# Peak-score PSUM split into two one-bank tiles, combined attention bias built on the PE, per-batch bias offsets spread over the run, and retimed lookahead, shifts and opening loads

A Trainium2 kernel in Tile, reviewed for correctness before it was run.

## The reference

~~~python
import numpy as np
import jax
import jax.numpy as jnp
def _softmax(x, axis=-1):
    return jax.nn.softmax(x, axis=axis)
def _gelu(x):
    return jax.nn.gelu(x, approximate=True)
def _silu(x):
    return jax.nn.silu(x)
def _sigmoid(x):
    return jax.nn.sigmoid(x)
def _layernorm(x, axis=-1, eps=1e-05):
    m = jnp.mean(x, axis=axis, keepdims=True)
    v = jnp.var(x, axis=axis, keepdims=True)
    return (x - m) / jnp.sqrt(v + eps)
def _scatter_add(tgt, idx, src, axis=0):
    return tgt.at[idx].add(src)
def _segment_sum(src, seg, n):
    return jax.ops.segment_sum(src, seg, n)
kernel_name = 'mk_prb_d1_jaxref_r8_bfec6f'
def setup_inputs(seed: int=0):
    np.random.seed(seed)
    _w = jnp.asarray
    def _L0_attn_setup():
        import jax, jax.numpy as jnp
        import numpy as np
        HEAD_NUM = 16
        NEG_BIG = 1000000.0
        key = jax.random.key(seed)
        ks = jax.random.split(key, 5)
        E = 128
        B, S = (1, 512)
        x = jax.random.normal(ks[0], (B, S, E), dtype=jnp.float32)
        W1 = jax.random.normal(ks[1], (E, 3 * E), dtype=jnp.float32) * (1.0 / np.sqrt(E))
        b1 = jax.random.normal(ks[2], (3 * E,), dtype=jnp.float32) * 0.02
        Wp = jax.random.normal(ks[3], (E, E), dtype=jnp.float32) * (1.0 / np.sqrt(E))
        bp = jax.random.normal(ks[4], (E,), dtype=jnp.float32) * 0.02
        return {'x': x, 'W1': W1, 'b1': b1, 'Wp': Wp, 'bp': bp}
    _L0_attn_in = _L0_attn_setup()
    def _L0_ffn_setup():
        import jax, jax.numpy as jnp
        import numpy as np
        TOP_K = 2
        def _ffn(x, gw, uw, dw):
            return jax.nn.silu(x @ gw.T) * (x @ uw.T) @ dw.T
        key = jax.random.key(seed)
        ks = jax.random.split(key, 8)
        w = lambda k, shape: jax.random.normal(k, shape, jnp.float32) * 0.02
        return dict(x=jax.random.normal(ks[0], (4, 256, 128), jnp.float32), gate_w=w(ks[1], (8, 128)), expert_gate=w(ks[2], (8, 352, 128)), expert_up=w(ks[3], (8, 352, 128)), expert_down=w(ks[4], (8, 128, 352)), shared_gate=w(ks[5], (352, 128)), shared_up=w(ks[6], (352, 128)), shared_down=w(ks[7], (128, 352)))
    _L0_ffn_in = _L0_ffn_setup()
    _d = {'L0_attn_x': _L0_attn_in['x'], 'L0_attn_W1': _L0_attn_in['W1'], 'L0_attn_b1': _L0_attn_in['b1'], 'L0_attn_Wp': _L0_attn_in['Wp'], 'L0_attn_bp': _L0_attn_in['bp'], 'L0_ffn_gate_w': _L0_ffn_in['gate_w'], 'L0_ffn_expert_gate': _L0_ffn_in['expert_gate'], 'L0_ffn_expert_up': _L0_ffn_in['expert_up'], 'L0_ffn_expert_down': _L0_ffn_in['expert_down'], 'L0_ffn_shared_gate': _L0_ffn_in['shared_gate'], 'L0_ffn_shared_up': _L0_ffn_in['shared_up'], 'L0_ffn_shared_down': _L0_ffn_in['shared_down']}
    _x0 = _d['L0_attn_x']
    _d['L0_attn_x'] = jax.random.normal(jax.random.fold_in(jax.random.key(seed), 1), (8, 512, 128), dtype=_x0.dtype)
    del _x0
    return _d
def reference(L0_attn_x, L0_attn_W1, L0_attn_b1, L0_attn_Wp, L0_attn_bp, L0_ffn_gate_w, L0_ffn_expert_gate, L0_ffn_expert_up, L0_ffn_expert_down, L0_ffn_shared_gate, L0_ffn_shared_up, L0_ffn_shared_down):
    def _L0_attn_ref(x, W1, b1, Wp, bp):
        import jax, jax.numpy as jnp
        import numpy as np
        HEAD_NUM = 16
        NEG_BIG = 1000000.0
        B, S, E = x.shape
        H = HEAD_NUM
        d = E // H
        dk = jnp.asarray(d, x.dtype) ** 0.5
        h = x @ W1 + b1
        h = jnp.swapaxes(h.reshape(B, S, H, 3 * d), 1, 2)
        q, k, v = (h[..., :d], h[..., d:2 * d], h[..., 2 * d:])
        w = jnp.einsum('bhqd,bhkd->bhqk', q, k) / dk
        mask = jnp.tril(jnp.ones((S, S), dtype=x.dtype))
        w = jax.nn.softmax(w * mask - (1.0 - mask) * NEG_BIG, axis=-1)
        a = jnp.einsum('bhqk,bhkd->bhqd', w, v)
        a = jnp.swapaxes(a, 1, 2).reshape(B, S, E)
        return a @ Wp + bp
    def _L0_ffn_ref(x, gate_w, expert_gate, expert_up, expert_down, shared_gate, shared_up, shared_down):
        import jax, jax.numpy as jnp
        import numpy as np
        TOP_K = 2
        def _ffn(x, gw, uw, dw):
            return jax.nn.silu(x @ gw.T) * (x @ uw.T) @ dw.T
        B, S, H = x.shape
        xf = x.reshape(-1, H)
        T = xf.shape[0]
        E = expert_gate.shape[0]
        shared = _ffn(xf, shared_gate, shared_up, shared_down)
        logits = xf @ gate_w.T
        probs = jax.nn.softmax(logits, axis=-1)
        topw, topi = jax.lax.top_k(probs, TOP_K)
        topw = topw / (topw.sum(-1, keepdims=True) + 1e-20)
        comb = jnp.zeros((T, E), xf.dtype).at[jnp.arange(T)[:, None], topi].add(topw)
        def body(acc, ws):
            gw, uw, dw, wcol = ws
            return (acc + _ffn(xf, gw, uw, dw) * wcol[:, None], None)
        routed, _ = jax.lax.scan(body, jnp.zeros_like(xf), (expert_gate, expert_up, expert_down, comb.T))
        return (shared + routed).reshape(B, S, H)
    x = L0_attn_x
    xn = _layernorm(x, axis=-1)
    x = x + _L0_attn_ref(xn, L0_attn_W1, L0_attn_b1, L0_attn_Wp, L0_attn_bp) + _L0_ffn_ref(xn, L0_ffn_gate_w, L0_ffn_expert_gate, L0_ffn_expert_up, L0_ffn_expert_down, L0_ffn_shared_gate, L0_ffn_shared_up, L0_ffn_shared_down)
    return x
_drawn_inputs = setup_inputs
def setup_inputs(seed=0):
    import zlib
    import numpy as np
    out = dict(_drawn_inputs(seed))
    spreads = {}
    factors = {'L0_attn_b1': 17.328,
     'L0_attn_bp': 15.961,
     'L0_ffn_gate_w': 8.0,
     'L0_ffn_expert_gate': 8.0,
     'L0_ffn_expert_up': 8.0,
     'L0_ffn_expert_down': 8.0,
     'L0_ffn_shared_gate': 5.959,
     'L0_ffn_shared_up': 5.908,
     'L0_ffn_shared_down': 5.937}
    for name, (base, spread) in spreads.items():
        noise = np.random.default_rng([zlib.crc32(name.encode()), seed]).standard_normal(out[name].shape)
        drawn = base * np.exp(spread * noise) if base else spread * noise
        out[name] = jnp.asarray(drawn.astype(out[name].dtype))
    for name, factor in factors.items():
        out[name] = (out[name] * factor).astype(out[name].dtype)
    return out
~~~

## The kernel before

This version passed the check below.

Parts that the change does not touch are left out, as marked.

~~~python
import struct
from contextlib import ExitStack
from functools import partial
import concourse.bass as bass
import concourse.tile as tile
from concourse import mybir
from concourse.bass import ds, ts
from concourse.masks import make_identity
from concourse._compat import with_exitstack
F32 = mybir.dt.float32
I32 = mybir.dt.int32
BF16 = mybir.dt.bfloat16
AF = mybir.ActivationFunctionType
ALU = mybir.AluOpType
AX = mybir.AxisListType
PSUM = bass.MemoryType.PSUM
PE = mybir.EngineType.PE
SP = mybir.EngineType.SP
DVE = mybir.EngineType.DVE
ACT = mybir.EngineType.Activation
DRAM = bass.MemoryType.DRAM
SYNC = mybir.DependencyInfo(mybir.DependencyClass.Sync, mybir.DependencyReason.DATA)
P = 128
B, S, E = 8, 512, 128
H, D = 16, 8
NC = S // P
NT = B * NC
NG = H // 4
HH = H // 2
NU = 3
NV = 2
FIRST = 7
MORE = (0, 9, 12, 15)
GATES = 32
EARLY = 10
NE = 8
FF = 352
NF = 3
FP = NF * P
TOPK = 2
NP = TOPK * NT * P
BLK = P
MB = 2
PAIR = MB * BLK
NB = (NP // BLK + NE - 1 + MB - 1) // MB * MB
BUSY = 33
WIPED = 12
AT_ONCE = 2
LAG = 3
EPS = 1e-5
MASKED = -1e30
LEAST = -3e38
PAIR_OF_ONES = struct.unpack("<f", b"\x80\x3f\x80\x3f")[0]
QK = 9 * D
@with_exitstack
def attn_moe_kernel(
    ctx: ExitStack,
    tc: tile.TileContext,
    x: bass.AP,
# ... lines 60 to 67 left out
    gate_w: bass.AP,
    w_exp: bass.AP,
    out: bass.AP,
):
    nc = tc.nc
    const = ctx.enter_context(tc.tile_pool(name="const", bufs=1))
    ctx.enter_context(tc.manual_schedule(engines={PE, DVE, ACT, SP}))
    eps_sb = const.tile([P, 1], F32, name="eps_sb")
    nc.vector.memset(eps_sb, EPS)
    x_sb = const.tile([P, NT, E], F32, name="x_sb")
    w1q_sb = const.tile([E, P], F32, name="w1q_sb")
    w1k_sb = const.tile([E, P], F32, name="w1k_sb")
    bq_sb = const.tile([P, 1], F32, name="bq_sb")
    bk_sb = const.tile([P, 1], F32, name="bk_sb")
    w1v_sb = const.tile([E, H * D], F32, name="w1v_sb")
    bv_sb = const.tile([P, 1], F32, name="bv_sb")
    gate_sb = const.tile([E, GATES], F32, name="gate_sb")
    ws_sb = const.tile([P, 3 * FP], F32, name="ws_sb")
    wp_sb = const.tile([E, E], F32, name="wp_sb")
    bp_sb = const.tile([P, E], F32, name="bp_sb")
    def load_x(b):
        nc.sync.dma_start(x_sb[:, ts(b, NC), :], x[b].rearrange("(c p) e -> p c e", p=P))
    root = const.tile([P, 1], F32, name="root")
    nc.scalar.activation(root, eps_sb, AF.Sqrt)
    load_x(0)
    nc.sync.dma_start(w1q_sb, w1q)
    nc.sync.dma_start(w1k_sb, w1k)
    nc.scalar.dma_start(gate_sb, gate_w)
    nc.scalar.dma_start(bq_sb, bq)
    nc.scalar.dma_start(bk_sb, bk)
    nc.scalar.dma_start(w1v_sb, w1v)
    load_x(1)
    nc.scalar.dma_start(bv_sb, bv)
    for b in range(2, B):
        load_x(b)
    ident = const.tile([P, P], F32, name="ident")
    make_identity(nc, ident)
    v_ext = []
    for i in range(NV):
        t = const.tile([P, NC, H, 32], F32, name=f"v_ext{i}")
        v_ext.append(t)
    qs, ks = [], []
    for i in range(NU):
        q = const.tile([P, HH, S], BF16, name=f"qs{i}")
        k = const.tile([P, HH, S], BF16, name=f"ks{i}")
        qs.append(q)
        ks.append(k)
    def ones_below(k):
        nc.gpsimd.memset(k[64:96].rearrange("p h s -> p (h s)").bitcast(F32), PAIR_OF_ONES)
    ones_below(ks[0])
    for t in v_ext:
        nc.gpsimd.memset(t, 0.0)
        nc.gpsimd.memset(t[:, :, :, D : D + 1], 1.0)
    mask_q = const.tile([P, P], BF16, name="mask_q")
    mask_k = const.tile([P, P], BF16, name="mask_k")
    for m, sign in ((mask_q, 1), (mask_k, -1)):
        nc.gpsimd.memset(m, 0.0)
        nc.gpsimd.affine_select(
            out=m, in_=m, pattern=[[-sign, P]], compare_op=ALU.is_ge, fill=MASKED,
            base=0, channel_multiplier=sign,
        )
    ident16 = const.tile([P, P], BF16, name="ident16")
    nc.scalar.copy(ident16, ident)
    ones16 = const.tile([P, P], BF16, name="ones16")
    nc.gpsimd.memset(ones16, 1.0)
    before = const.tile([P, P], BF16, name="before")
    nc.gpsimd.affine_select(
        out=before, in_=ones16, pattern=[[1, P]], compare_op=ALU.is_gt, fill=0.0,
        base=0, channel_multiplier=-1,
    )
    count_i = const.tile([P, NB], I32, name="count_i")
    nc.gpsimd.iota(count_i, pattern=[[1, NB]], base=0, channel_multiplier=0)
    rank = const.tile([P, NE], F32, name="rank")
    for e in range(NE):
        nc.vector.memset(rank[:, e : e + 1], float(NE - e))
    upto = const.tile([P, NE, NE], F32, name="upto")
    nc.gpsimd.memset(upto, 1.0)
    nc.gpsimd.affine_select(
        out=upto, in_=upto, pattern=[[1, NE], [-1, NE]], compare_op=ALU.is_ge, fill=0.0,
        base=0, channel_multiplier=0,
    )
    peaks = const.tile([P, 4, 17], F32, name="peaks")
    nc.vector.memset(peaks, LEAST)
    xnT = const.tile([E, NT * P], F32, name="xnT")
    rows_attT = const.tile([P, NT * P], F32, name="rows_attT")
    rows = rows_attT.rearrange("p (t e) -> p t e", e=E)
    attT = rows_attT
    weight = const.tile([P, TOPK, NT], F32, name="weight")
    slot = const.tile([P, TOPK, NT], I32, name="slot")
    expert = const.tile([P, NB], I32, name="expert")
    dram1 = ctx.enter_context(tc.tile_pool(name="dram1", bufs=1, space=DRAM))
    slots = dram1.tile([NB * BLK, E], F32, name="slots")
    results = dram1.tile([NB * BLK, E], F32, name="results")
    def pool(name, bufs, **kw):
        return ctx.enter_context(tc.tile_pool(name=name, bufs=bufs, **kw))
# ... lines 163 to 173 left out
    def misc(shape, name, dtype=F32):
        return mi_ps.tile(shape, dtype, tag="mi", name=name)
    a_sb, in_dram, parts_of, first_dram = {}, {}, {}, []
    def project_qk(b, i):
        if i == 0:
            p_new = qk.tile([P, 2, 3, S], BF16, name="parts")
            r_new = qk.tile([P, 2, S], F32, name="rest")
# ... lines 181 to 199 left out
    def store_part(i, p):
        if i == 0 and p == 0:
            dq = dram.tile([3, D * H, S], BF16, name="dq")
            dk = dram.tile([5, D * H, S], BF16, name="dk")
            first_dram.extend((dq, dk))
            in_dram[0] = tuple(t.rearrange("p (d h) s -> (p d) h s", h=H) for t in first_dram)
        for q in (p, p + 3):
            if q < (3, 5)[i]:
                nc.sync.dma_start(first_dram[i][q], parts_of[0][0][:, i, p])
    def store_qk(b, i):
        parts, _ = parts_of[b]
        if i == 0:
            dq = dram.tile([3, D * H, S], BF16, name="dq")
            nc.sync.dma_start(dq.rearrange("p m s -> m p s"), parts[:, 0])
            in_dram[b] = (dq.rearrange("p (d h) s -> (p d) h s", h=H),)
        else:
            dk = dram.tile([5, D * H, S], BF16, name="dk")
            nc.sync.dma_start(dk[:3].rearrange("p m s -> m p s"), parts[:, 1])
            nc.sync.dma_start(dk[3:].rearrange("p m s -> m p s"), parts[:, 1, :2])
            in_dram[b] += (dk.rearrange("p (d h) s -> (p d) h s", h=H),)
    def project_v(b):
        ps = misc([P, NC, H, D], "v_ps")
        for c in range(NC):
            nc.tensor.matmul(
                ps[:, c].rearrange("p h d -> p (h d)"),
                lhsT=xnT[:, ts(b * NC + c, P)], rhs=w1v_sb, start=True, stop=True,
            )
        nc.scalar.copy(v_ext[b % NV][:, :, :, :D], ps)
    def fetch(u, h0=0, h1=HH):
        b, half = divmod(u, 2)
        heads = slice(half * HH + h0, half * HH + h1)
        rows_q, rows_k = in_dram[b]
        for r in range(3):
            nc.sync.dma_start(qs[u % NU][24 * r : 24 * r + 24, h0:h1], rows_q[:, heads])
        for r in range(3):
            d = nc.sync.dma_start(
                ks[u % NU][24 * r : 24 * r + 24, h0:h1], rows_k[8 * r : 8 * r + 24, heads]
            )
        return d.ins
    def rows_of(n, jj):
        u, h = n // 2 % NU, n % 2 * 4 + jj
        return qs[u][:, h, :], ks[u][:, h, :]
    TILES = [("wide", 0), ("wide", 2), ("mixed", 0), ("mixed", 2), ("half", 0)]
    NTILES = len(TILES)
    def fill(n, kind, j, bare):
        ps = w_ps.tile([P, 2, S], F32, name="scT")
        def part(out_, jj, width):
            q, k = rows_of(n, jj)
            i = NC - width // P
            nc.tensor.matmul(
                out_, lhsT=k[: QK + 3, ts(i, P)], rhs=q[: QK + 3, i * P :], start=True, stop=bare
            )
            if not bare:
                nc.tensor.matmul(out_[:, :P], lhsT=ident16, rhs=mask_k, start=False, stop=True)
        for t in range(2):
            if kind == "half":
                for u in range(2):
                    part(ps[:, t, ts(u, 2 * P)], 2 * t + u, 2 * P)
                continue
            at_ = 0
            for w in (S,) if kind == "wide" else (3 * P, P):
                part(ps[:, t, at_ : at_ + w], j + t, w)
                at_ += w
        return ps
    AT = (3, 0, 1, 2)
    peak_ps = m_ps.tile([P, 2, S], F32, name="sc")
    ahead = []
    def prepare(n, i):
        if i < 4:
            nc.scalar.copy(
                peak_ps[:, 1].rearrange("p (b k) -> p b k", k=P),
                mask_q.unsqueeze(1).to_broadcast([P, NC, P]),
            )
        ahead.append(i)
    def peak_scores(n, i):
        ready_ = bool(ahead)
        ahead.clear()
        ps = peak_ps
        def part(out_, jj, c, keys, start, stop=True):
            q, k = rows_of(n, jj)
            nc.tensor.matmul(
                out_, lhsT=q[:QK, ts(c, P)], rhs=k[:QK, keys], start=start, stop=stop,
                skip_group_check=True,
            )
        if i == 4:
            for jj in range(4):
                t, u = divmod(jj, 2)
                part(ps[:, t, ts(u, 2 * P)], jj, 2, slice(0, 2 * P), u == 0)
            return ps
        for b, c in enumerate(AT):
            part(ps[:, 1, ts(b, P)], i, c, ts(c, P), not ready_ and b == 0, ready_)
        if not ready_:
            nc.tensor.matmul(
                ps[:, 1].rearrange("p (b k) -> p b k", k=P), lhsT=ident16,
                rhs=mask_q.unsqueeze(1).to_broadcast([P, NC, P]), start=False, stop=True,
                skip_group_check=True,
            )
        part(ps[:, 0, :P], i, 1, slice(0, P), True)
        part(ps[:, 0, P:], i, 3, slice(0, 3 * P), True)
        return ps
    def maxima(n, i, between):
        ps = peak_scores(n, i)
        between()
        if i < 4:
            for t in (1, 0):
                nc.vector.tensor_reduce(
                    peaks[:, i, 8 + 4 * t : 12 + 4 * t],
                    ps[:, t].rearrange("p (b k) -> p b k", k=P), AX.X, ALU.max,
                )
            return
        nc.vector.tensor_reduce(
            peaks[:, :, 16], ps.rearrange("p t (u k) -> p (t u) k", u=2), AX.X, ALU.max
        )
    def shift_parts(n):
        top = at.tile([P, 4, NC], F32, name="row_max")
        nc.vector.tensor_reduce(top[:, :, 3], peaks[:, :, 9:13], AX.X, ALU.max)
        nc.vector.tensor_tensor(top[:, :, :3], peaks[:, :, 0:17:8], peaks[:, :, 13:16], ALU.max)
        m = top.rearrange("p j c -> p (j c)")
        parts = at.tile([P, 3, 16], BF16, name="m_parts")
        rest = at.tile([P, 16], F32, name="m_rest")
        nc.vector.scalar_tensor_tensor(parts[:, 0], m, -2.0, m, ALU.mult, ALU.add)
        nc.vector.scalar_tensor_tensor(rest, m, -1.0, parts[:, 0], ALU.mult, ALU.subtract)
        nc.vector.scalar_tensor_tensor(parts[:, 1], rest, 2.0, rest, ALU.mult, ALU.subtract)
        nc.vector.tensor_tensor(parts[:, 2], rest, parts[:, 1], ALU.subtract)
        return parts
    def shift(n, parts):
        ps = misc([48, P], "mT_ps", BF16)
        nc.tensor.transpose(ps, parts.rearrange("p r m -> p (r m)"), ident16)
        mT = at.tile([48, P], BF16, name="mT")
        nc.vector.tensor_copy(mT, ps)
        return partial(put_shift, n, mT)
    def put_shift(n, mT):
        for r in range(3):
            d = nc.sync.dma_start(
                qs[n // 2 % NU][QK + r : QK + r + 1, ts(n % 2, 4), :].rearrange(
                    "o h (c s) -> o (h c) s", s=P
                ),
                mT[ts(r, 16)],
            )
        return d.ins
    def weigh(n, kind, j, on_pool):
        ps = fill(n, kind, j, on_pool)
        pT = pr.tile([P, 2, S], F32, name="pT")
        nc.scalar.activation(pT, ps, AF.Exp, scale=D**-0.5)
        if on_pool:
            if kind == "half":
                diagonals = [pT.rearrange("p t (u k) -> p (t u) k", u=2)[:, :, :P]]
            else:
                diagonals = [pT[:, :, :P]] + ([pT[:, :, 3 * P :]] if kind == "mixed" else [])
            with tc.issue_after(sent[-1]):
                for d in diagonals:
                    nc.gpsimd.affine_select(
                        out=d, in_=d, pattern=[[0, d.shape[1]], [1, P]], compare_op=ALU.is_ge,
                        fill=0.0, base=0, channel_multiplier=-1,
                    )
        return pT
    def attend(n, tiles, av):
        b, g = divmod(n, NG)
        def add(jj, c, weights):
            nc.tensor.matmul(
                av[32 * jj : 32 * jj + 32, c * P :], lhsT=v_ext[b % NV][:, c, 4 * g + jj, :],
                rhs=weights, start=(c == 0), stop=(c == NC - 1), skip_group_check=True,
            )
        heads = [(j + t, pT[:, t]) for _, j, pT in reversed(tiles) for t in range(2)]
        kind = tiles[0][0]
        if kind == "wide":
            for jj, w in heads:
                add(jj, 0, w)
        elif kind == "mixed":
            for jj, w in heads:
                add(jj, 1, w[:, : 3 * P])
            for jj, w in heads:
                add(jj, 3, w[:, 3 * P :])
        else:
            for t, w in heads:
                for u in range(2):
                    add(2 * t + u, 2, w[:, ts(u, 2 * P)])
    group_sums = {}
    def evacuate(n, av):
        o_sb = at.tile([P, S], F32, name="o_sb")
        nc.scalar.copy(o_sb, av)
        group_sums[n] = o_sb
    def divide(n):
        b, g = divmod(n, NG)
        o_sb = group_sums.pop(n)
        ot = misc([P, NC, 4, 32], "ot")
        for c in range(NC):
            nc.tensor.transpose(ot[:, c].rearrange("p j s -> p (j s)"), o_sb[:, ts(c, P)], ident)
        rden = at.tile([P, NC, 4, 1], F32, name="rden")
        nc.vector.reciprocal(rden, ot[:, :, :, D : D + 1])
        if g == 0:
            a_new = at.tile([P, NC, E], F32, name="a_new")
            a_sb[b] = a_new
        nc.vector.tensor_tensor(
            a_sb[b][:, :, ts(g, 4 * D)].rearrange("p c (j d) -> p c j d", d=D),
            ot[:, :, :, :D], rden.to_broadcast([P, NC, 4, D]), ALU.mult,
        )
    def turn(b):
        ps = misc([E, S], "aT_ps")
        for c in range(NC):
            nc.tensor.transpose(ps[:, ts(c, P)], a_sb[b][:, c, :], ident)
        nc.scalar.copy(attT[:, ts(b, S)], ps)
    def whole_bias():
        columns = ln.tile([P, P], F32, name="bv_columns", bufs=1)
        nc.vector.tensor_scalar(columns, ident, 0.0, bv_sb, ALU.mult, ALU.add)
        ps = misc([P, E], "bias_ps")
        nc.tensor.matmul(ps, lhsT=columns, rhs=wp_sb, start=True, stop=True)
        nc.vector.tensor_tensor(bp_sb, ps, bp_sb, ALU.add)
    def offset(b):
        xb = x_sb[:, ts(b, NC), :]
        nc.gpsimd.tensor_tensor(xb, xb, bp_sb.unsqueeze(1).to_broadcast([P, NC, E]), ALU.add)
    def join(b):
        ps = misc([P, NC, E], "p_ps")
        for c in range(NC):
            nc.tensor.matmul(
                ps[:, c], lhsT=attT[:, ts(b * NC + c, P)], rhs=wp_sb, start=True, stop=True
            )
        xb = x_sb[:, ts(b, NC), :]
        nc.vector.tensor_tensor(xb, ps, xb, ALU.add)
    stream = [("shared", j) for j in range(EARLY)]
    stream += [("routed", j) for j in range(NB // MB)]
    stream += [("shared", j) for j in range(EARLY, NT // MB)]
    weights, held, turned, hidden = {}, {}, {}, {}
    later_pools = {}
    sent, stored = [], []
    def load_weights(k, c):
        if k >= len(stream) or stream[k][0] == "shared":
            return
        j = MB * stream[k][1] + c
        e = nc.sync.value_load(expert[0:1, j : j + 1], min_val=0, max_val=NE - 1)
        w = later_pools["wexp"].tile([P, 3 * FP], F32, name="w")
        nc.sync.dma_start(w, w_exp[ds(e, 1)].rearrange("o p f -> p (o f)"))
        weights.setdefault(k, []).append(w)
    def load_slots(k):
        if k >= len(stream) or stream[k][0] == "shared":
            return
        j = stream[k][1]
        s = later_pools["inp"].tile([P, MB, E], F32, name="s")
        own = k < EARLY + 3
        with tc.issue_after(sent[-1]):
            d = (nc.gpsimd if own else nc.sync).dma_start(
                s, slots[ts(j, PAIR)].rearrange("(c p) e -> p c e", p=P)
            )
        for i in sent:
            tc.add_manual_dep(d.ins, i.name, SYNC, reason="any pair may be in this block")
        held[k] = s
    def turn_slots(k):
        kind, j = stream[k]
        if kind == "shared":
            turned[k] = [ws_sb], xnT[:, ts(j, PAIR)]
            return
        s = held.pop(k)
        ps = misc([E, PAIR], "s_ps")
        for c in range(MB):
            nc.tensor.transpose(ps[:, ts(c, P)], s[:, c, :], ident)
        sT = later_pools["inp"].tile([E, PAIR], F32, name="sT")
        nc.scalar.copy(sT, ps)
        turned[k] = weights[k], sT
    def chunk(k, f):
        w, sT = turned[k]
        if f == 0:
            h_new = hid.tile([P, NF, PAIR], F32, name="h")
            hidden[k] = h_new
        h = hidden[k]
        gu = gu_ps.tile([P, 2, PAIR], F32, tag="gu", name="gu")
        for i in range(2):
            for c in range(len(w)):
                part = ts(c, PAIR // len(w))
                nc.tensor.matmul(
                    gu[:, i, part], lhsT=w[c][:, ds(i * FP + f * P, P)], rhs=sT[:, part],
                    start=True, stop=True,
                )
        th = res.tile([P, PAIR], F32, name="th")
# ... lines 473 to 476 left out
    def down(k, c):
# ... lines 478 to 486 left out
        if kind == "routed":
            if c == 0:
                o_new = res.tile([P, MB, E], F32, name="o")
# ... lines 490 to 501 left out
    def experts():
        turn_slots(0)
        turn_slots(1)
        for k in range(len(stream)):
# ... lines 506 to 510 left out
            if k >= EARLY:
                load_slots(k + 3)
            yield partial(chunk, k, 1), (
                ([partial(down, k - 1, 1)] if k else [])
                + ([partial(turn_slots, k + 1)] if last else [])
            )
            load_weights(k + 2, 0)
            if last:
                load_slots(k + 3)
            yield partial(chunk, k, 2), (
                [partial(turn_slots, k + 2)] if k + 2 < len(stream) and k + 2 != EARLY else []
            )
            load_weights(k + 2, 1)
        yield None, [partial(down, len(stream) - 1, c) for c in range(MB)]
    def send(i, t):
        d = nc.gpsimd.indirect_dma_start(
            slots, bass.IndirectOffsetOnAxis(ap=slot[:, i, t : t + 1], axis=0), rows[:, t, :], None,
        )
        if sent:
            tc.declare_no_dep(d.ins, group="sends", reason="no two pairs share a slot")
        tc.add_to_no_dep_group("sends", d.ins)
        sent.append(d.ins)
    got = {}
    def collect(t, i):
        r = later_pools["got"].tile([P, E], F32, name="r")
        nc.gpsimd.indirect_dma_start(
            r, None, results, bass.IndirectOffsetOnAxis(ap=slot[:, i, t : t + 1], axis=0)
        )
        got[t, i] = r
    def add_up(t, i):
        nc.vector.scalar_tensor_tensor(
            x_sb[:, t, :], got.pop((t, i)), weight[:, i, t : t + 1], x_sb[:, t, :],
            ALU.mult, ALU.add,
        )
    def store(b):
        nc.sync.dma_start(out[b].rearrange("(c p) e -> p c e", p=P), x_sb[:, ts(b, NC), :])
    beside = experts()
    aside = []
    late = []
    total_steps = B * NG * NTILES
    ready = {}
    def due(step, f):
        ready.setdefault(step, []).append(f)
    looked = []
    def look(step, between=lambda: None):
        t = len(looked)
        if t >= total_steps:
            return lambda: None
        looked.append(step)
        n, i = divmod(t, NTILES)
        maxima(n, i, between)
        if i < NTILES - 1:
            return lambda: None
        if n == 0:
            return partial(shift_parts, n)
        return lambda: due(step + 2, partial(shift, n, shift_parts(n)))
    def side(step, most):
        for f in ready.pop(step, []):
            then(step, f())
        for _ in range(most):
            if aside:
                aside.pop(0)()
    first = {}
    def then(step, more):
        if more is not None:
            first.setdefault(step + 1, []).append(more)
    def begin(step):
        for f in first.pop(step, []):
            f()
    def extra():
        do, more = next(beside, (None, []))
        if do is not None:
            do()
        aside.extend(more)
    early = ExitStack()
    ro = early.enter_context(tc.tile_pool(name="router", bufs=1))
    none = ro.tile([P, NT + 1, NE], BF16, name="none")
    nc.vector.memset(none, 0.0)
    ln = early.enter_context(tc.tile_pool(name="ln", bufs=3))
    count = ro.tile([P, NB], F32, name="count")
    nc.gpsimd.tensor_copy(count, count_i)
    logits = ro.tile([P, NT, NE], F32, name="logits")
    zeros = ro.tile([P, WIPED * E], F32, name="zeros")
    nc.gpsimd.memset(zeros, 0.0)
    mv = ro.tile([P, NT, 2], F32, name="mv")
    rstd = ro.tile([P, NT], F32, name="rstd")
    less = ro.tile([P, NT], F32, name="less")
    def clear(k0, k1, behind):
        for k in range(k0, k1):
            d = nc.gpsimd.dma_start(
                slots[k * WIPED * P : (k + 1) * WIPED * P].rearrange("(p c) e -> p (c e)", p=P),
                zeros,
            )
            tc.add_manual_dep(d.ins, behind.name, SYNC, reason="the queues are theirs till then")
    def measure(t0, t1):
        for t in range(t0, t1):
            stats = ln.tile([P, 6], F32, name="stats")
            nc.vector.bn_stats(stats, x_sb[:, t, :])
            nc.vector.bn_aggr(mv[:, t, :], stats)
    def measure_many(t0, t1):
        k = t1 - t0
        half = ro.tile([P, k, 6], F32, name=f"halves{t0}")
        for t in range(t0, t1):
            nc.vector.bn_stats(half[:, t - t0], x_sb[:, t, :])
        diff = ro.tile([P, k], F32, name=f"diff{t0}")
        both = ro.tile([P, k], F32, name=f"both_halves{t0}")
        nc.vector.tensor_tensor(diff, half[:, :, 1], half[:, :, 4], ALU.subtract)
        nc.vector.tensor_tensor(both, half[:, :, 2], half[:, :, 5], ALU.add)
        nc.vector.scalar_tensor_tensor(diff, diff, 0.25, diff, ALU.mult, ALU.mult)
        nc.vector.scalar_tensor_tensor(
            mv[:, t0:t1, 1], both, 1.0 / E, diff, ALU.mult, ALU.add
        )
        nc.vector.tensor_tensor(mv[:, t0:t1, 0], half[:, :, 1], half[:, :, 4], ALU.add)
    def scale(b0, b1, mean=1.0):
        these = slice(b0 * NC, b1 * NC)
        std = ln.tile([P, (b1 - b0) * NC], F32, name=f"std{b0}", bufs=1)
# ... lines 627 to 655 left out
    def gates(b0):
# ... lines 657 to 662 left out
        lgT = ln.tile([P, S], F32, name="lgT", bufs=1)
# ... lines 664 to 676 left out
    def warm(k):
        ps = gu_ps.tile([P, NT * NE], F32, tag="gu", name="warm_ps")
# ... lines 679 to 683 left out
    def route():
        rank_b = rank.unsqueeze(1).to_broadcast([P, NT, NE])
        lmax = ro.tile([P, NT], F32, name="lmax")
# ... lines 687 to 689 left out
        for i in range(TOPK):
            if i:
                rest = ro.tile([P, NT, NE], F32, name="rest")
                nc.vector.scalar_tensor_tensor(rest, hots[0], MASKED, logits, ALU.mult, ALU.add)
                left = rest
                top = ro.tile([P, NT], F32, name=f"top{i}")
# ... lines 696 to 698 left out
            cand = ro.tile([P, NT, NE], F32, name=f"cand{i}")
# ... lines 700 to 703 left out
            first = ro.tile([P, NT], F32, name=f"first{i}")
            nc.vector.tensor_reduce(first, cand, AX.X, ALU.max)
            hot = ro.tile([P, NT, NE], F32, name=f"hot{i}")
            nc.vector.tensor_tensor(hot, cand, spread(first), ALU.is_equal)
            hots.append(hot)
        both = ro.tile([P, NT + 1, NE], BF16, name="both")
# ... lines 710 to 723 left out
        total = ro.tile([P, NE], F32, name="total")
        nc.vector.tensor_copy(total, total_ps)
        most = NT * P // BLK
        full_at = ro.tile([P, most], F32, name="full_at")
        nc.vector.tensor_scalar_mul(full_at, count[:, :most], float(BLK))
        over = ro.tile([P, NE, most], F32, name="over")
# ... lines 730 to 733 left out
        blocks = ro.tile([P, NE], F32, name="blocks")
        nc.vector.tensor_reduce(blocks, over, AX.X, ALU.add)
        sums = ro.tile([P, NE, NE], F32, name="sums")
# ... lines 737 to 739 left out
        ends = ro.tile([P, NE], F32, name="ends")
        nc.vector.tensor_reduce(ends, sums, AX.X, ALU.add)
        starts = ro.tile([P, NE], F32, name="starts")
        nc.vector.tensor_tensor(starts, ends, blocks, ALU.subtract)
        where = ro.tile([P, NT, NE], F32, name="where")
# ... lines 745 to 749 left out
        for i in range(TOPK):
            own = ro.tile([P, NT, NE], F32, name=f"own{i}")
            nc.vector.tensor_tensor(own, where, hots[i], ALU.mult)
            own_sum = ro.tile([P, NT], F32, name=f"own_sum{i}")
# ... lines 754 to 759 left out
        done = ro.tile([P, NB, NE], F32, name="done")
# ... lines 761 to 764 left out
        which = ro.tile([P, NB], F32, name="which")
# ... lines 766 to 768 left out
        prob = ro.tile([P, NT, NE], F32, name="prob")
        nc.vector.tensor_tensor(prob, logits, spread(lmax), ALU.subtract)
        nc.scalar.activation(prob, prob, AF.Exp)
        psum = ro.tile([P, NT], F32, name="psum")
        nc.vector.tensor_reduce(psum, prob, AX.X, ALU.add)
        nc.vector.reciprocal(psum, psum)
        chosen = []
        for i in range(TOPK):
            p_ = ro.tile([P, NT], F32, name=f"p{i}")
            nc.vector.tensor_tensor(p_, tops[i], lmax, ALU.subtract)
            nc.scalar.activation(p_, p_, AF.Exp)
            nc.vector.tensor_tensor(p_, p_, psum, ALU.mult)
            chosen.append(p_)
        wsum = ro.tile([P, NT], F32, name="wsum")
        nc.vector.scalar_tensor_tensor(
            wsum, chosen[0], 1e-20, chosen[1], ALU.add, ALU.add
        )
        nc.vector.reciprocal(wsum, wsum)
        for i in range(TOPK):
            nc.vector.scalar_tensor_tensor(
                weight[:, i], chosen[i], 0.5, wsum, ALU.mult, ALU.mult
            )
    routing = route()
    done_routing = []
    def some_routing():
        if not done_routing and next(routing, "end") == "end":
            done_routing.append(True)
            early.close()
            later_pools["wexp"] = pool("wexp", 3 * MB)
# ... lines 798 to 809 left out
    for p in (1, 2):
        for i in range(2):
            parts, rest = parts_of[0]
            if p == 1:
                nc.scalar.copy(parts[:, i, 1, :], rest[:, i, :])
            else:
                nc.vector.tensor_tensor(
                    parts[:, i, 2, :], rest[:, i, :], parts[:, i, 1, :], ALU.subtract
                )
            store_part(i, p)
    for k in ks[1:]:
        ones_below(k)
    norm_rows(1)
    norm_rows(2)
    warm(20)
    norm_turn(1)
    measure_many(3 * NC, 5 * NC)
    fetch(0, 0, 4)
    fetch(0, 4, HH)
    all_there = fetch(1)
    nc.sync.dma_start(ws_sb, w_exp[NE])
    nc.sync.dma_start(wp_sb, wp)
    nc.sync.dma_start(bp_sb, bp.to_broadcast([P, E]))
    scale(3, 5, 0.5)
    norm_turn(2)
    norm_rows(3)
    norm_rows(4)
    project_v(0)
    measure_many(5 * NC, NT)
    warm(6)
    norm_turn(3)
    scale(5, B, 0.5)
    warm(4)
    norm_turn(4)
    warm(6)
    for b in range(5, B):
        norm_rows(b)
    clear(0, AT_ONCE, all_there)
    gathers = [(t, i) for t in range(NT) for i in range(TOPK)]
    first_step, routed_from, routed_to = -2, 33, 122
    chunks = {}
    for a, z, k in (
        (first_step, routed_from, NF * EARLY),
        (routed_from, routed_to, NF * (NB // MB)),
        (routed_to, total_steps - 2, NF * (NT // MB - EARLY)),
    ):
        for m in range(z - a):
# ... lines 857 to 859 left out
    for s_ in early_steps:
        chunks[s_] = 0 if s_ in light else 1
    last_shift = total_steps - FIRST
    def some_chunks(step, last):
        for _ in range(max(chunks.get(step, 0) - 1, 0) if last else min(chunks.get(step, 0), 1)):
            extra()
    for t in range(FIRST):
        step = t - FIRST
        begin(step)
        if t == NTILES:
            def onward():
                clear(AT_ONCE, NB // WIPED, shift(0, parts_then)())
            look(step, onward)
        else:
            parts_then = look(step)()
        if t == 0:
            gates(0)
        if t == 1:
            gates_by_token(0)
        if t in (1, 2, 3):
            norm_turn(4 + t)
        if t == 4:
            nc.scalar.activation(root, eps_sb, AF.Tanh)
            warm(6)
        if t == 5:
            gates(4)
        if t == 6:
            gates_by_token(4)
            whole_bias()
            for b in range(B):
                offset(b)
        if step >= first_step:
            some_chunks(step, False)
        side(step, 2)
    for b in range(1, B):
        at_ = 20 * (b - 1) - 2 if b > 1 else 4
        due(at_, partial(project_qk, b, 0))
        due(at_ + 1, partial(split_qk, b, 0))
        due(at_ + 1, partial(project_qk, b, 1))
        due(at_ + 2, partial(split_qk, b, 1))
        due(at_ + 3, partial(project_v, b))
    fetches = {20 * b + 4: 2 * b + 2 for b in range(1, B - 1)}
    fetches.update({20 * b + 14: 2 * b + 3 for b in range(B - 1)})
    fetches[8] = 2
    for n in range(B * NG):
        b, g = divmod(n, NG)
        waiting = []
        for i, (kind, j) in enumerate(TILES):
            step = n * NTILES + i
            begin(step)
            if step in fetches:
                fetch(fetches[step])
            on_pool = step >= BUSY and len(stored) < NB // MB
            waiting.append((kind, j, weigh(n, kind, j, on_pool)))
            parts_then = look(step)
            some_chunks(step, False)
            if step in light:
                warm(5)
            parts_then()
            if step not in MORE and len(looked) < total_steps:
                prepare(*divmod(len(looked), NTILES))
            some_routing()
# ... lines 922 to 924 left out
            if i == 1:
                av = av_ps.tile([P, S], F32, name="av")
            if i in (1, 3, 4):
                late = [partial(attend, n, waiting, av)]
                waiting = []
            side(step, 2)
            some_chunks(step, True)
            if step in MORE:
                look(step)()
                prepare(*divmod(len(looked), NTILES))
            if len(stored) == NB // MB:
                for _ in range(2 + (step % 3 == 0)):
                    if gathers:
                        t, i_ = gathers.pop(0)
                        collect(t, i_)
                        due(step + LAG, partial(add_up, t, i_))
                        if i_ and t % NC == NC - 1 and t < MB * EARLY:
                            due(max(step + LAG + 1, last_shift), partial(store, t // NC))
        late.append(partial(evacuate, n, av))
        due(step + 2, partial(divide, n))
        if g == NG - 1:
            due(step + 3, partial(turn, b))
            due(step + 4, partial(join, b))
    for f in late:
        f()
    while aside or beside is not None:
        do, more = next(beside, (None, []))
        if do is None and not more and not aside:
            break
        if do is not None:
            do()
        aside.extend(more)
# ... lines 957 to 959 left out
    for step in sorted(ready):
        for f in ready[step]:
            more = f()
            if more is not None:
                more()
    while gathers:
# ... lines 966 to 969 left out
_OUT = (B, S, E)
def _lay_out(inp):
# ... lines 972 to 975 left out
    def by_dim(v):
        return np.swapaxes(v, -1, -2).reshape(*v.shape[:-2], D * H)
    def experts(name):
        return np.concatenate([a[f"L0_ffn_expert_{name}"], a[f"L0_ffn_shared_{name}"][None]], axis=0)
    pad = ((0, 0), (0, 0), (0, FP - FF))
    w_gate = np.pad(experts("gate").transpose(0, 2, 1), pad)
# ... lines 982 to 984 left out
    arrays = {
# ... lines 986 to 994 left out
        "gate_w": np.pad(a["L0_ffn_gate_w"].T, ((0, 0), (0, GATES - NE))),
        "w_exp": np.concatenate([w_gate, w_up, w_down], axis=2),
    }
    return {f"in_{k}_dram": np.ascontiguousarray(v) for k, v in arrays.items()}
def kernel(**inputs):
    import concourse.bacc as bacc
    from concourse.bass_utils import run_bass_kernel_spmd
    nc = bacc.Bacc("TRN2", target_bir_lowering=False, num_devices=1)
    arrays = _lay_out(inputs)
    args = [
        nc.dram_tensor(k, v.shape, mybir.dt.from_np(v.dtype), kind="ExternalInput").ap()
        for k, v in arrays.items()
    ]
    args.append(nc.dram_tensor("out_0_dram", _OUT, F32, kind="ExternalOutput").ap())
# ... lines 1009 to 1013 left out
~~~

## The change

The change takes work off the start of the kernel and off the Vector engine. The row-maximum scores get two separate one-bank PSUM tiles, and the `i == 4` reduction is split into one per bank, so each bank can be refilled as soon as its own reduction is done. The combined output bias is accumulated on the PE into a new `bias_sb`. It is then added to the residual one batch at a time on GpSimd instead of for all eight batches in the prologue. The second unit's fetch, the first shifts and the extra lookahead steps are retimed so that the first exponentials start sooner.

~~~diff
--- before.py
+++ after.py
@@ -29,9 +29,9 @@
 HH = H // 2
 NU = 3
 NV = 2
 FIRST = 7
-MORE = (0, 9, 12, 15)
+MORE = (0, 12, 18, 24)
 GATES = 32
 EARLY = 10
 NE = 8
 FF = 352
@@ -84,8 +84,9 @@
     gate_sb = const.tile([E, GATES], F32, name="gate_sb")
     ws_sb = const.tile([P, 3 * FP], F32, name="ws_sb")
     wp_sb = const.tile([E, E], F32, name="wp_sb")
     bp_sb = const.tile([P, E], F32, name="bp_sb")
+    bias_sb = const.tile([P, E], F32, name="bias_sb")
     def load_x(b):
         nc.sync.dma_start(x_sb[:, ts(b, NC), :], x[b].rearrange("(c p) e -> p c e", p=P))
     root = const.tile([P, 1], F32, name="root")
     nc.scalar.activation(root, eps_sb, AF.Sqrt)
@@ -261,21 +262,22 @@
                 part(ps[:, t, at_ : at_ + w], j + t, w)
                 at_ += w
         return ps
     AT = (3, 0, 1, 2)
-    peak_ps = m_ps.tile([P, 2, S], F32, name="sc")
+    left_ps = m_ps.tile([P, S], F32, name="sc_left")
+    diag_ps = m_ps.tile([P, S], F32, name="sc_diag")
+    banks = (left_ps, diag_ps)
     ahead = []
     def prepare(n, i):
         if i < 4:
             nc.scalar.copy(
-                peak_ps[:, 1].rearrange("p (b k) -> p b k", k=P),
+                diag_ps.rearrange("p (b k) -> p b k", k=P),
                 mask_q.unsqueeze(1).to_broadcast([P, NC, P]),
             )
         ahead.append(i)
     def peak_scores(n, i):
         ready_ = bool(ahead)
         ahead.clear()
-        ps = peak_ps
         def part(out_, jj, c, keys, start, stop=True):
             q, k = rows_of(n, jj)
             nc.tensor.matmul(
                 out_, lhsT=q[:QK, ts(c, P)], rhs=k[:QK, keys], start=start, stop=stop,
@@ -283,34 +285,36 @@
             )
         if i == 4:
             for jj in range(4):
                 t, u = divmod(jj, 2)
-                part(ps[:, t, ts(u, 2 * P)], jj, 2, slice(0, 2 * P), u == 0)
-            return ps
+                part(banks[t][:, ts(u, 2 * P)], jj, 2, slice(0, 2 * P), u == 0)
+            return
         for b, c in enumerate(AT):
-            part(ps[:, 1, ts(b, P)], i, c, ts(c, P), not ready_ and b == 0, ready_)
+            part(diag_ps[:, ts(b, P)], i, c, ts(c, P), not ready_ and b == 0, ready_)
         if not ready_:
             nc.tensor.matmul(
-                ps[:, 1].rearrange("p (b k) -> p b k", k=P), lhsT=ident16,
+                diag_ps.rearrange("p (b k) -> p b k", k=P), lhsT=ident16,
                 rhs=mask_q.unsqueeze(1).to_broadcast([P, NC, P]), start=False, stop=True,
                 skip_group_check=True,
             )
-        part(ps[:, 0, :P], i, 1, slice(0, P), True)
-        part(ps[:, 0, P:], i, 3, slice(0, 3 * P), True)
-        return ps
+        part(left_ps[:, :P], i, 1, slice(0, P), True)
+        part(left_ps[:, P:], i, 3, slice(0, 3 * P), True)
+        return
     def maxima(n, i, between):
-        ps = peak_scores(n, i)
+        peak_scores(n, i)
         between()
         if i < 4:
             for t in (1, 0):
                 nc.vector.tensor_reduce(
                     peaks[:, i, 8 + 4 * t : 12 + 4 * t],
-                    ps[:, t].rearrange("p (b k) -> p b k", k=P), AX.X, ALU.max,
+                    banks[t].rearrange("p (b k) -> p b k", k=P), AX.X, ALU.max,
                 )
             return
-        nc.vector.tensor_reduce(
-            peaks[:, :, 16], ps.rearrange("p t (u k) -> p (t u) k", u=2), AX.X, ALU.max
-        )
+        for t in range(2):
+            nc.vector.tensor_reduce(
+                peaks[:, 2 * t : 2 * t + 2, 16],
+                banks[t].rearrange("p (u k) -> p u k", u=2), AX.X, ALU.max,
+            )
     def shift_parts(n):
         top = at.tile([P, 4, NC], F32, name="row_max")
         nc.vector.tensor_reduce(top[:, :, 3], peaks[:, :, 9:13], AX.X, ALU.max)
         nc.vector.tensor_tensor(top[:, :, :3], peaks[:, :, 0:17:8], peaks[:, :, 13:16], ALU.max)
@@ -400,15 +404,19 @@
             nc.tensor.transpose(ps[:, ts(c, P)], a_sb[b][:, c, :], ident)
         nc.scalar.copy(attT[:, ts(b, S)], ps)
     def whole_bias():
         columns = ln.tile([P, P], F32, name="bv_columns", bufs=1)
-        nc.vector.tensor_scalar(columns, ident, 0.0, bv_sb, ALU.mult, ALU.add)
+        nc.gpsimd.tensor_scalar(columns, ident, 0.0, bv_sb, ALU.mult, ALU.add)
         ps = misc([P, E], "bias_ps")
-        nc.tensor.matmul(ps, lhsT=columns, rhs=wp_sb, start=True, stop=True)
-        nc.vector.tensor_tensor(bp_sb, ps, bp_sb, ALU.add)
+        nc.tensor.matmul(ps, lhsT=columns, rhs=wp_sb, start=True, stop=False)
+        nc.tensor.matmul(ps, lhsT=ident, rhs=bp_sb, start=False, stop=True)
+        nc.scalar.copy(bias_sb, ps)
     def offset(b):
         xb = x_sb[:, ts(b, NC), :]
-        nc.gpsimd.tensor_tensor(xb, xb, bp_sb.unsqueeze(1).to_broadcast([P, NC, E]), ALU.add)
+        with tc.issue_after(sent[-1]) if sent else ExitStack():
+            nc.gpsimd.tensor_tensor(
+                xb, xb, bias_sb.unsqueeze(1).to_broadcast([P, NC, E]), ALU.add
+            )
     def join(b):
         ps = misc([P, NC, E], "p_ps")
         for c in range(NC):
             nc.tensor.matmul(
@@ -562,9 +570,9 @@
         if i < NTILES - 1:
             return lambda: None
         if n == 0:
             return partial(shift_parts, n)
-        return lambda: due(step + 2, partial(shift, n, shift_parts(n)))
+        return lambda: due(step + (2 if n > 3 else 1), partial(shift, n, shift_parts(n)))
     def side(step, most):
         for f in ready.pop(step, []):
             then(step, f())
         for _ in range(most):
@@ -824,13 +832,12 @@
     warm(20)
     norm_turn(1)
     measure_many(3 * NC, 5 * NC)
     fetch(0, 0, 4)
-    fetch(0, 4, HH)
-    all_there = fetch(1)
-    nc.sync.dma_start(ws_sb, w_exp[NE])
+    unit_there = fetch(0, 4, HH)
     nc.sync.dma_start(wp_sb, wp)
     nc.sync.dma_start(bp_sb, bp.to_broadcast([P, E]))
+    nc.sync.dma_start(ws_sb, w_exp[NE])
     scale(3, 5, 0.5)
     norm_turn(2)
     norm_rows(3)
     norm_rows(4)
@@ -843,9 +850,9 @@
     norm_turn(4)
     warm(6)
     for b in range(5, B):
         norm_rows(b)
-    clear(0, AT_ONCE, all_there)
+    clear(0, AT_ONCE, unit_there)
     gathers = [(t, i) for t in range(NT) for i in range(TOPK)]
     first_step, routed_from, routed_to = -2, 33, 122
     chunks = {}
     for a, z, k in (
@@ -867,9 +874,10 @@
         step = t - FIRST
         begin(step)
         if t == NTILES:
             def onward():
-                clear(AT_ONCE, NB // WIPED, shift(0, parts_then)())
+                shift(0, parts_then)()
+                clear(AT_ONCE, NB // WIPED, fetch(1))
             look(step, onward)
         else:
             parts_then = look(step)()
         if t == 0:
@@ -877,18 +885,18 @@
         if t == 1:
             gates_by_token(0)
         if t in (1, 2, 3):
             norm_turn(4 + t)
+        if t == 3:
+            whole_bias()
+            offset(0)
         if t == 4:
             nc.scalar.activation(root, eps_sb, AF.Tanh)
             warm(6)
         if t == 5:
             gates(4)
         if t == 6:
             gates_by_token(4)
-            whole_bias()
-            for b in range(B):
-                offset(b)
         if step >= first_step:
             some_chunks(step, False)
         side(step, 2)
     for b in range(1, B):
@@ -941,8 +949,10 @@
                         if i_ and t % NC == NC - 1 and t < MB * EARLY:
                             due(max(step + LAG + 1, last_shift), partial(store, t // NC))
         late.append(partial(evacuate, n, av))
         due(step + 2, partial(divide, n))
+        if n % NG == 2 and b + 1 < B:
+            due(step, partial(offset, b + 1))
         if g == NG - 1:
             due(step + 3, partial(turn, b))
             due(step + 4, partial(join, b))
     for f in late:
~~~

## The check

The check is the build for the chip, then a run in the instruction-level simulator with its race detector on. The run must end, and the outputs must be finite and agree with the reference within bounds. The ways it can end:

A. it passes
B. a data race: two accesses to the same memory (SBUF, PSUM or DRAM) that nothing orders, a PSUM bank conflict among them
C. a semaphore race: a wait that different increments can meet, or an increment or clear that is not ordered with a wait and can change what the wait sees
D. deadlock or hang: instructions wait on each other for ever, whether the build finds the cycle, the simulator stops, or the run times out
E. NaN or inf turns up in an output or on the way
F. wrong values: finite, but they differ from the reference by more than the check allows
G. a read of memory that was never written or still holds another tile's data, or an access out of bounds
H. the build refuses the kernel: no space, an operand or instruction that the hardware rules do not allow, or a check of the builder such as low-precision accumulation
I. the chip stops the program with an error

## The review, before the run

**Bias offsets, the place that deserves the least trust.** Formerly `for b in range(B): offset(b)` ran at `t == 6`, ahead of everything that stores. Now only `offset(0)` runs in the prologue. The others are registered by `due(step, partial(offset, b + 1))` in the outer `n` loop, after the inner loop over `TILES` has ended.

At that point `step` is `n * NTILES + 4`. The call `side(step, 2)` for that same step has already run inside the inner loop, and it did `ready.pop(step, [])`. The new entry therefore goes under a key that no later `side` call visits. The neighbouring lines use `step + 2`, `step + 3` and `step + 4`, which are still in the future.

With NG = 4 the stranded keys are 14, 34, 54, 74, 94, 114 and 134, for batches 1 to 7. The only other visible consumer is the final `for step in sorted(ready)`, which runs after all 160 steps.

**Who reads x_sb before that.** `store(b)` for batches 0 to 4 (`t < MB * EARLY` = 20 tiles) is due at `max(step + LAG + 1, last_shift)`, with `last_shift` = 160 - 7 = 153. NB is 72, so there are 36 routed pairs, and their chunks are planned up to step 122. The gathers should start near step 124, at two or three per step.

Batch 1 needs 16 gathers and batch 4 needs 40. Both are done by about step 142, so all five stores come due at 153. `side(153, 2)` issues them inside the main loop.

The stores of batches 1 to 4 are thus traced before `offset(1)` to `offset(4)`. Dependency tracking then makes the late offset wait for the store's read. It is a clean write-after-read, so there is no race, and the stored rows lack the bias.

**Size.** `bp` has deviation 0.02 × 15.96 ≈ 0.32. `bv @ Wp` has about 0.02 × 17.33 ≈ 0.35. Together about 0.47 is missing from every element of four batches, against outputs of rough size 5. That is several percent and finite. Batch 0 is right. Batches 5 to 7 are right if their stores come after the final flush; that code is not shown.

**Bias arithmetic: safe.** `columns` holds `bv` along partitions. `columns.T @ wp_sb` plus `ident.T @ bp_sb` gives `bv @ Wp + bp` on every row. The start/stop flags form one group in one bank. `ln` is still open at `t == 3`.

**PSUM split: safe.** Two [P, 512] fp32 tiles are one bank each, two in all as before. For `i == 4`, `start` is true at `u == 0` in each bank, and the second half overwrites cleared bits. Writing `peaks[:, 2*t : 2*t+2, 16]` keeps head order `2t + u`. The prefilled mask relies on bits already set in the diagonal bank. Earlier full-width matmuls set them, and a Scalar engine copy does not change them (the Trainium skill, "PSUM — Partial Sum Buffer").

**Lookahead: safe.** With `MORE = (0, 12, 18, 24)` the last look of n = 1, 2, 3, 4, 5, 6 falls at steps 1, 6, 11, 15, 19, 24. `put_shift` follows at 3, 8, 13, 18, 22, 27, ahead of `weigh` at 5, 10, 15, 20, 25, 30. Unit 2 is fetched at step 8 and first looked at in step 12. Unit 3 is fetched at 14 and looked at in 20.

**`fetch(1)` in `onward`: safe.** It is traced at t = 5, and n = 2 is first read by the look at step 2. It returns the last DMA instruction, so `clear` still gets a valid dependency.

**GpSimd order: no cycle found.** The prologue offset waits on PE and ACT work that needs `columns`, `ident`, `wp_sb` and `bp_sb`. The late offsets are placed behind `sent[-1]`, which exists by then. `gpsimd.tensor_scalar` with a [P, 1] scalar is new in `whole_bias` and a small build risk.

**Uninitialised reads: none found.** `bias_sb` is fully written before use.

Chances: A 6%, B 2%, C 1%, D 4%, E 1%, F 82%, G 1%, H 3%, I 0%.

Forecast: F.

## The result

The version gave wrong values.

~~~text
output 0 (8, 512, 128): relative error 5.861e-02 (under 2e-2 is asked for); farthest at (1, 102, 116): 16.7534122467041 for 17.859542846679688
~~~

## The repair

A later version passed the same check. Against the failing version:

~~~diff
--- before.py
+++ after.py
@@ -945,19 +945,19 @@
                     if gathers:
                         t, i_ = gathers.pop(0)
                         collect(t, i_)
                         due(step + LAG, partial(add_up, t, i_))
                         if i_ and t % NC == NC - 1 and t < MB * EARLY:
                             due(max(step + LAG + 1, last_shift), partial(store, t // NC))
         late.append(partial(evacuate, n, av))
         due(step + 2, partial(divide, n))
         if n % NG == 2 and b + 1 < B:
-            due(step, partial(offset, b + 1))
+            due(step + 1, partial(offset, b + 1))
         if g == NG - 1:
             due(step + 3, partial(turn, b))
             due(step + 4, partial(join, b))
     for f in late:
         f()
     while aside or beside is not None:
         do, more = next(beside, (None, []))
         if do is None and not more and not aside:
             break
~~~

## Why

**The fault** is one queue entry made for a step whose turn is over. The changed line is `due(step, partial(offset, b + 1))`, placed in the body of the loop over `n` after the inner loop over `TILES`. There `step` still holds its last inner value, `n * NTILES + 4`.

Each inner trip calls `side(step, 2)`, and `side` empties its key once: `for f in ready.pop(step, [])`. For the last trip of that `n`, this has already happened. The `due` call then recreates the same key with `setdefault`, and no later trip asks for it.

The condition `n % NG == 2 and b + 1 < B` holds for n = 2, 6, 10, 14, 18, 22 and 26. The stranded keys are 14, 34, 54, 74, 94, 114 and 134, for batches 1 to 7. In the printed code they run only in the closing `for step in sorted(ready)`, after all 160 steps. Batch 0 escapes because the prologue calls `offset(0)` directly at `t == 3`.

Meanwhile the loop queues `partial(store, t // NC)` for tiles below `MB * EARLY` = 20, which covers batches 0 to 4, at `max(step + LAG + 1, last_shift)`. `last_shift` is 153. A store queued for 153 is emitted inside the loop and reads `x_sb` there. The offset emitted later writes the same rows. The framework orders that write after the store's read, so no race is reported and the stored rows lack `bias_sb`.

**The message fits.** The farthest element is (1, 102, 116), in batch 1, the first batch whose offset was stranded. The output is short by 17.8595 − 16.7534 = 1.106. The missing term is `bv @ Wp + bp`, with a spread near 0.47 per element by the input scales, so about 2.4 deviations. That is ordinary for the extreme of 128 columns. 1.106 / 17.86 is 6.2e-2, not 5.861e-02, so the reported figure is not that element's own ratio.

**The repair** changes `due(step, ...)` to `due(step + 1, ...)`. The keys become 15, 35, 55, 75, 95, 115 and 135. Each is the first step of the following `n`, so `side` pops it one trip later. The last, 135, comes before 153, so every offset precedes those early stores in program order. This is a cure: the add is now emitted before the read, and the tolerance of the check is untouched.

It is the only line that differs. The version that passed therefore still contains the split PSUM tiles, the PE-built bias, `nc.gpsimd.tensor_scalar`, the new `MORE`, the shift timing and the moved `fetch(1)`. None of these caused the failure.

**Not settled:** the error per batch was not printed. Whether batches 5 to 7 were also wrong depends on where their stores stand relative to the final flush, and those lines are left out above. The exact step of each early store depends on where `stored` grows, also left out. That batch 1 came out wrong agrees with its store being emitted before the flush.

## On a chip

Yes. The order of the store and the late add is fixed in the emitted program, so a chip would write the same rows without the bias, and nothing in this fault would raise an error. This rests on the code; no run on a chip is shown.

## The review in hindsight

The review was right, in cause and in letter. The step that decided it was comparing the key of the new `due` with the moment that key is consumed: "The call `side(step, 2)` for that same step has already run inside the inner loop". It then asked who reads `x_sb` before the final flush, and found the stores due at 153. That separated a harmless delay from a missing term, and the following write-after-read argument ruled out a race.

Two figures were weaker than they looked. The "rough size 5" of the outputs was stated without being worked out, so "several percent" was an estimate that happened to fit 5.861e-02. The start of the gathers "near step 124" came from the planned chunk counts, since the line that fills `stored` is left out. Neither was needed to see the stranded keys, but the second bears on the outcome: a store due after step 159 would have run in the same sorted flush, behind the offsets. The review properly left batches 5 to 7 open.

## What to carry to other kernels

When work is put into a queue keyed by step, compare the key with the point where that key is drained. An entry added after the drain of its own step may run only in a final flush, or never. When a one-time setup is split into deferred pieces, list every reader of the target, decide which of them need the piece, and check that it is emitted before the first reader that needs it and after every reader that must see the old value, as the layer norm must here. Dependency tracking keeps program order safe, so a piece emitted too late can give clean wrong values and not a race report.
